# Rotated multi-head retention, attention pooling and a quantised gated MLP

A Trainium2 kernel in raw Bass, and a series of changes to it. Each change is traced through the code, then its result is given.

Each engine runs its own program, and hand-placed semaphore counts are the only order between them. Eight groups of 512 tokens pass through rotation, projections, decay-weighted products and a residual add into `x1`, which SP stores to `x1_dram`, raising `x1_out` by 16 per group. The pooled result is then quantised into `xq`, and four blocks of eleven 512-column tiles form the gated product `hid`, nine tiles per block by DVE and the two `LENT` tiles by Pool. `hid` is as large as `arena` and reuses the bytes of the earlier buffers, `x1` among them. A global maximum sets the scale for an int8 copy of `hid`, which the down projection turns into the output after `x1` is read back and added.

## The inputs

The reference program's inputs, by name, type and shape:

~~~text
x: float32 [64, 64, 256]
condB_deltat: float32 [64]
itok_B_0_2: int32 [64]
L0_cond_amplitudes: float32 [64]
L0_cond_frequencies: float32 [64]
L0_attn_W_qkv: float32 [768, 256]
L0_attn_W_o: float32 [256, 256]
L0_attn_log_gamma: float32 [16]
L0_cond2_W1: float32 [256, 64]
L0_cond2_b1: float32 [64]
L0_cond2_v: float32 [64]
L0_ffn_clip_x: float32 [1]
L0_ffn_clip_down: float32 [1]
L0_ffn_w_gate: float32 [704, 256]
L0_ffn_w_up: float32 [704, 256]
L0_ffn_w_down: float32 [256, 704]
~~~

## The kernel

This version passes the check below. Parts that the changes do not touch are left out, as marked.

~~~python
from contextlib import ExitStack
import numpy as np
import concourse.bass as bass
from concourse import mybir
ALU = mybir.AluOpType
ACT = mybir.ActivationFunctionType
AX = mybir.AxisListType
F32 = mybir.dt.float32
F32R = mybir.dt.float32r
BF16 = mybir.dt.bfloat16
I32 = mybir.dt.int32
I8 = mybir.dt.int8
RMAX = bass.bass_isa.ReduceOp.max
P = 128
B, S, D = 64, 64, 256
NH, DK = 16, 16
NA = 64
NI = 704
TOK = B * S
DC = D // P
HC = NH // DC
HW = D // 2
PP = 4
TG = PP * P
G = TOK // TG
NPAIR = TOK // P
IC = -(-NI // P)
LAST = IC - 1
IH = NI - LAST * P
TB = 1024
NB = TOK // TB
U = 2 * LAST + 1
LENT = (3, 7)
OWN = tuple(u for u in range(U) if u not in LENT)
TURN = [2 * i for i in range(LAST)] + [U - 1] + [2 * i + 1 for i in range(LAST)]
T_HALF = LAST + 1
T_LENT = (3, 4, 5)
QMAX = 127.0
LN_EPS = 1e-5
NEG = 1e30
TWO_PI = 2.0 * np.pi
# ... lines 42 to 44 left out
ROUND = 1.5 * 2.0**23
RSQRT_SEED = float(0x5F3759DF)
NEWTON = 3
def build(nc, x, deltat, kinds, amp, freq, w_qkv, w_o, log_gamma, w1, b1, v, clip_x, clip_down, w_gate, w_up, w_down, out):
    x_g = x.rearrange("b s d -> (b s) d").rearrange("(g p q) d -> g q p d", p=PP, q=P)
    out_c = out.rearrange("b s d -> (b s) d").rearrange("(n k q) d -> n q k d", k=2, q=P)
    x1_dram = nc.dram_tensor("x1_dram", [TOK, D], F32).ap()
    x1_g = x1_dram.rearrange("(g p q) d -> g q p d", p=PP, q=P)
    x1_c = x1_dram.rearrange("(n k q) d -> n q k d", k=2, q=P)
    with ExitStack() as ctx:
        def sb(name, shape, dt=F32):
            return ctx.enter_context(nc.sbuf_tensor(name, shape, dt))
        def sem(name):
            return ctx.enter_context(nc.semaphore(name))
        bank = [ctx.enter_context(nc.psum_tensor(f"bank{i}", [P, 512], F32)) for i in range(8)]
        arena = sb("arena", [P, NB * U * 512])
        at = [0]
        def carve(n):
            at[0] += n
            return arena[:, at[0] - n:at[0]]
        qblk = carve(DC * HC * TG).rearrange("p (c h t) -> p c h t", c=DC, h=HC)
        vpad = carve(PP * 2 * 512).rearrange("p (n b k) -> p n b k", n=PP, b=2)
        dec = carve(4 * 512).rearrange("p (i k) -> p i k", i=4)
        kT = carve(DC * TG).rearrange("p (c t) -> p c t", c=DC)
        ksq = carve(DC * TG).rearrange("p (c k) -> p c k", c=DC)
# ... lines 70 to 81 left out
        def raw(rows, cols, dt=F32):
            n = rows * cols * (1 if dt == I8 else 4) // 4
            at_raw[0] += n
            return pooled[:, at_raw[0] - n:at_raw[0]].bitcast(dt).rearrange("p (r d) -> p r d", r=rows)
        raw_qkv, raw_o = raw(3 * DC, D), raw(DC, D)
        raw_gu, raw_d = [raw(IC, D) for _ in range(2)], raw(DC, NI)
        gu_8, d_8 = [raw(IC, D, I8) for _ in range(2)], raw(DC, NI, I8)
        x1_in = pooled[:, 0:4 * 2 * D].rearrange("p (j k d) -> p j k d", j=4, k=2)
        fin = pooled[:, 4 * 2 * D:8 * 2 * D].rearrange("p (j k d) -> p j k d", j=4, k=2)
# ... lines 91 to 95 left out
        decay = early[:, NPAIR * S:NPAIR * S + NH * S].rearrange("p (h t) -> p h t", h=NH)
        half_n = NPAIR // 2
        mask_t = early[:, 3072:4096].rearrange("p (n l) -> p n l", n=half_n)
        xin = sb("xin", [P, PP, D])
        wT, wT_lo = sb("wT", [P, 3, DC, D], F32R), sb("wT_lo", [P, 3, DC, D], F32R)
# ... lines 101 to 103 left out
        w1_hi, w1_lo = sb("w1_hi", [P, DC, NA], F32R), sb("w1_lo", [P, DC, NA], F32R)
        b1_col = sb("b1_col", [NA, 1])
        v_col = sb("v_col", [NA, 1])
        v_rep = sb("v_rep", [P, S])
        gT = [sb(f"guT{i}", [P, DC, NI], BF16) for i in range(2)]
        gT5 = [sb(f"guT5{i}", [P, DC, 2, P], BF16) for i in range(2)]
        dT = sb("dT", [P, IC + 1, D], BF16)
        d_row = sb("d_row", [P, D])
        d_diag = sb("d_diag", [P, DC, P])
        ident = sb("ident", [P, P])
        identb = sb("identb", [P, P], BF16)
        ones = sb("ones", [P, P])
        hmask = sb("hmask", [P, HC])
        bmask = sb("bmask", [P, 2])
        dt_all = sb("dt_all", [P, NPAIR, 2])
        dt_b = sb("dt_b", [P, NPAIR])
        kind_i = sb("kind_i", [P, NPAIR, 2], I32)
        kind = sb("kind", [P, 2, NPAIR])
        f_col = sb("f_col", [P, 1])
        a_col = sb("a_col", [P, 1])
        ang = sb("ang", [P, 6, NPAIR])
        a_pow = sb("a_pow", [P, NPAIR])
        cs = sb("cs", [P, 2, NPAIR])
        cs_g = sb("cs_g", [P, 2, PP])
        lg = sb("lg", [P, 5, NH])
        clip = sb("clip", [P, 2])
        clip_s = sb("clip_s", [P, 3, 2])
        steps = sb("steps", [P, S])
        base = sb("base", [P, 5, S])
        cnt = sb("cnt", [P, NPAIR])
        var = sb("var", [P, DC, PP, HC])
        newton = sb("newton", [P, 3, DC * PP * HC])
        seed = sb("seed", [P, 1, DC * PP * HC], I32)
        rs_b = sb("rs_b", [P, 2, PP, NH])
        sm = sb("sm", [P, PP, S])
        ex = sb("ex", [P, PP, S])
        sm_c = sb("sm_c", [P, 4, PP])
        p_max = sb("p_max", [P, DC * G])
        x_sc = sb("x_sc", [P, 8])
        g_inv = sb("g_inv", [P, 2, IC])
        g_sc = sb("g_sc", [P, 2, IC])
        d_amax = sb("d_amax", [P, 3, DC])
        gu_x = sb("gu_x", [P, 2, IC])
        q8 = sb("q8", [P, 2, DC * 512], I8)
        silu = sb("silu", [P, 4, 512])
        early_ints = silu[:, :, :].rearrange("p u k -> p (u k)").bitcast(BF16)
        gu_ints = [early_ints[:, i * IC * D:(i + 1) * IC * D].rearrange("p (r d) -> p r d", r=IC) for i in range(2)]
        d_ints = sb("d_ints", [P, DC, NI], BF16)
        up = xin[:, :, :].rearrange("p n d -> p (n d)").rearrange("p (r k) -> p r k", r=2)
        q_a = silu[:, 3, :]
        h_max = sb("h_max", [P, NB, U])
        u_col = sb("u_col", [P, U])
        h_sc = sb("h_sc", [P, 8])
        k_col = sb("k_col", [P, IC])
        h8 = silu[:, :, :].rearrange("p u k -> p (u k)").bitcast(I8)[:, 0:U * 512].rearrange("p (u k) -> p u k", k=512)
        early_t = dec[:, 0:2, :].rearrange("p u k -> p (u k)").rearrange("p (n l) -> p n l", n=half_n)
        ld_qkv, ld_o, ld_lg, ld_trig, ld_amp, ld_small, ld_d = sem("ld_qkv"), sem("ld_o"), sem("ld_lg"), sem("ld_trig"), sem("ld_amp"), sem("ld_small"), sem("ld_d")
        ld_gu = [sem("ld_gate"), sem("ld_up")]
        xin_in, xres_in, x1_out = sem("xin_in"), sem("xres_in"), sem("x1_out")
        pool_c, dve_c, act_c = sem("pool_chain"), sem("dve_chain"), sem("act_chain")
        consts = sem("consts")
        base_ok = sem("base_ok")
        zeros = sem("zeros")
        kinds_f = sem("kinds_f")
        masks_on = sem("masks_on")
        xl_ok, x1l_ok, wl_ok, w1_ok = (sem(n) for n in ("xl_ok", "x1l_ok", "wl_ok", "w1_ok"))
        w_tr, w_ok, wk_ok = sem("w_tr"), sem("w_ok"), sem("wk_ok")
        ang_ok, trig_ok, pow_ok = sem("ang_ok"), sem("trig_ok"), sem("pow_ok")
        lg_abs, lg_exp, lg_one, lg_ln, lg_ok = (sem(n) for n in ("lg_abs", "lg_exp", "lg_one", "lg_ln", "lg_ok"))
        dec_arg, dec_exp, dec_ok = sem("dec_arg"), sem("dec_exp"), sem("dec_ok")
        g_sc_ok, d_sc_ok = sem("g_sc_ok"), sem("d_sc_ok")
        rot_c, rot_half, rot_done = sem("rot_chain"), sem("rot_half"), sem("rot_done")
        xT_tr, xT_ok = sem("xT_tr"), sem("xT_ok")
        k_mm, kT_ok, q_mm, qa_ok, q0_ok, q1_ok = (sem(n) for n in ("k_mm", "kT_ok", "q_mm", "qa_ok", "q0_ok", "q1_ok"))
        kn_tr, ksq_ok, v_mm, v_ok = sem("kn_tr"), sem("ksq_ok"), sem("v_mm"), sem("v_ok")
        attn_c, cond_c = sem("attn_chain"), sem("cond_chain")
        s_mm, dec_done, y_mm, yT_ok, o_mm, x1_done = (sem(n) for n in ("s_mm", "dec_done", "y_mm", "yT_ok", "o_mm", "x1_done"))
        x1T_tr, x1T_ok, w1_mm, tanh_ok, sv_mm = (sem(n) for n in ("x1T_tr", "x1T_ok", "w1_mm", "tanh_ok", "sv_mm"))
        s_sub, ex_ok, p_ok, p_tr, pT_ok, pl_mm, pl_cp, pl_ok = (sem(n) for n in ("s_sub", "ex_ok", "p_ok", "p_tr", "pT_ok", "pl_mm", "pl_cp", "pl_ok"))
        gu_int, gu_tr, gu_ok, d_int, d_tr, dT_ok, dg_ok, dr_mm, dr_ok = (
            sem(n) for n in ("gu_int", "gu_tr", "gu_ok", "d_int", "d_tr", "dT_ok", "dg_ok", "dr_mm", "dr_ok"))
        xm_ok, xm_all, xs_ok = sem("xm_ok"), sem("xm_all"), sem("xs_ok")
        q8_ok, xq_ok, xq0_ok, g_mm, u_mm, silu_ok = (sem(n) for n in ("q8_ok", "xq_ok", "xq0_ok", "g_mm", "u_mm", "silu_ok"))
        up_ok, h_ok, hl_ok = sem("up_ok"), sem("h_ok"), sem("hl_ok")
        hm_done, hm_ok, hm_all, hs_ok = sem("hm_done"), sem("hm_ok"), sem("hm_all"), sem("hs_ok")
        h80_ok = sem("h80_ok")
        h8_ok, hq_ok, d_mm, sc_ok = (sem(n) for n in ("h8_ok", "hq_ok", "d_mm", "sc_ok"))
        fin_ok = [sem(f"fin_ok{j}") for j in range(4)]
        x1_in_ok = [sem(f"x1_in_ok{j}") for j in range(4)]
        out_ok = [sem(f"out_ok{j}") for j in range(4)]
        block = ctx.enter_context(nc.Block())
        W_ORDER = [1, 0, 2, 3]
        TRIG, SMALL = 16 * 3, 16 * 6
        S_SEQ = [(0, 0), (1, 0), (0, 1), (1, 1), (2, 0), (2, 1), (3, 0), (3, 1)]
        S_SLOT = [0, 1, 2, 3, 0, 2, 1, 3]
        S_BANK = [7, 6, 4, 5]
        S_LAST = [max(i for i, (q, _) in enumerate(S_SEQ) if q == p) for p in range(PP)]
        def allowed(engine, link, i, scratch):
            m = mask[:, half_n * i:half_n * i + half_n, :]
            def by_kind(k):
                return kind[:, k, half_n * i:half_n * i + half_n].unsqueeze(2).to_broadcast([P, half_n, S])
            def cols(k):
                return base[:, k, :].unsqueeze(1).to_broadcast([P, half_n, S])
            link(engine.tensor_tensor(m, by_kind(0), cols(3), ALU.mult))
            link(engine.tensor_tensor(scratch, by_kind(1), cols(4), ALU.mult))
            link(engine.tensor_tensor(m, m, scratch, ALU.add))
            return engine.tensor_tensor(m, m, cols(2), ALU.add)
        def own(n, u):
            return len(OWN) * n + OWN.index(u) + 1
        def lent(n, u):
            return len(LENT) * n + LENT.index(u) + 1
        def made(engine, n, u):
            if u in OWN:
                engine.wait_ge(h_ok, own(n, u))
            else:
                engine.wait_ge(hl_ok, lent(n, u))
        def before(u):
            return (u - 4, False) if u >= 4 else (max(v for v in range(U) if v % 4 == u), True)
        @block.sync
        def _(sp):
# ... lines 224 to 244 left out
            with sp.Fori(1, G) as g:
                sp.wait_ge(rot_done, g)
                sp.dma_start(xin[:, :, :], x_g[g]).then_inc(xin_in, 16)
                sp.wait_ge(x1_done, PP * g)
                sp.dma_start(x1_g[g - 1], x1[:, :, :]).then_inc(x1_out, 16)
                sp.dma_start(xres[:, :, :], x_g[g]).then_inc(xres_in, 16)
            sp.wait_ge(x1_done, PP * G)
            sp.dma_start(x1_g[G - 1], x1[:, :, :]).then_inc(x1_out, 16)
            sp.wait_ge(x1_out, 16 * G)
            sp.wait_ge(xq0_ok, 1)
            sp.wait_ge(xq_ok, 2 * NB - 1)
# ... lines 256 to 268 left out
        def _(pool):
            count = [0]
            def link(ins):
                count[0] += 1
                ins.then_inc(pool_c, 1)
                pool.wait_ge(pool_c, count[0])
# ... lines 275 to 296 left out
            def split_q(g):
                pool.wait_ge(qa_ok, g + 1)
                pool.tensor_tensor(qblk[:, 0, 0, :], q_a, hmask[:, 0:1].to_broadcast([P, TG]), ALU.mult).then_inc(q0_ok, 1)
                for h in range(1, HC):
                    pool.tensor_scalar(qblk[:, 0, h, :], q_a, hmask[:, h:h + 1], 1.0, ALU.mult, ALU.mult).then_inc(q0_ok, 1)
            def rotate(g):
                pool.tensor_copy(cs_g[:, :, :], cs[:, :, bass.ds(PP * g, PP)]).then_inc(rot_c, 1)
                pool.wait_ge(xin_in, 16 * g + 16)
                pool.wait_ge(rot_done, g)
                pool.wait_ge(xT_tr, DC * g)
                pool.wait_ge(rot_c, 5 * g - 4)
# ... lines 308 to 311 left out
                pool.wait_ge(rot_c, 5 * g - 2)
                pool.tensor_tensor(xrot[:, :, 0:HW], rot[:, 0, :, :], rot[:, 1, :, :], ALU.subtract).then_inc(rot_half, 1)
                pool.wait_ge(rot_half, g)
                pool.tensor_tensor(rot[:, 0, :, :], xin[:, :, 0:HW], s, ALU.mult).then_inc(rot_c, 1)
                pool.tensor_tensor(rot[:, 1, :, :], xin[:, :, HW:D], c, ALU.mult).then_inc(rot_c, 1)
                pool.wait_ge(rot_c, 5 * g)
                pool.tensor_tensor(xrot[:, :, HW:D], rot[:, 0, :, :], rot[:, 1, :, :], ALU.add).then_inc(rot_done, 1)
            for b in range(2):
                half = slice(S * b, S * b + S)
                link(pool.affine_select(out=base[half, 0, :], in_=base[half, 0, :], compare_op=ALU.is_ge, fill=0.0, base=0,
                                        pattern=[[-1, S]], channel_multiplier=1))
                link(pool.affine_select(out=base[half, 1, :], in_=base[half, 1, :], compare_op=ALU.is_ge, fill=0.0, base=0,
                                        pattern=[[1, S]], channel_multiplier=-1))
                link(pool.affine_select(out=base[half, 2, :], in_=base[half, 2, :], compare_op=ALU.not_equal, fill=0.0, base=0,
                                        pattern=[[1, S]], channel_multiplier=-1))
            pool.tensor_tensor(base[:, 3, :], base[:, 0, :], base[:, 2, :], ALU.subtract).then_inc(base_ok, 1)
            pool.tensor_tensor(base[:, 4, :], base[:, 1, :], base[:, 2, :], ALU.subtract).then_inc(base_ok, 1)
            pool.wait_ge(base_ok, 2)
            pool.wait_ge(dec_exp, 1)
            for b in range(2):
                half = slice(S * b, S * b + S)
                pool.affine_select(out=decay[half, :, :], in_=decay[half, :, :], compare_op=ALU.is_ge, fill=0.0, base=0,
                                   pattern=[[0, NH], [1, S]], channel_multiplier=-1).then_inc(dec_ok, 1)
                pool.wait_ge(dec_ok, b + 1)
            split_q(0)
            rest = slice(PP, NPAIR)
            link(pool.tensor_tensor(a_pow[:, rest], a_col[:, 0:1].to_broadcast([P, NPAIR - PP]), dt_b[:, rest], ALU.pow))
            pool.wait_ge(trig_ok, 2)
            link(pool.tensor_tensor(cs[:, 0, rest], a_pow[:, rest], ang[:, 5, rest], ALU.mult))
            link(pool.tensor_tensor(cs[:, 1, rest], a_pow[:, rest], ang[:, 4, rest], ALU.mult))
            rotate(1)
            pool.wait_ge(kinds_f, 2)
            allowed(pool, link, 0, mask_t).then_inc(masks_on, 1)
            with pool.Fori(1, G - 1) as g:
                split_q(g)
                rotate(g + 1)
            split_q(G - 1)
            pool.wait_ge(xm_ok, 1)
            pool.partition_all_reduce(x_sc[:, 1:2], x_sc[:, 0:1], P, RMAX).then_inc(xm_all, 1)
            pool.wait_ge(x1_out, 16 * G)
            with pool.Fori(0, NB) as n:
                for r, u in enumerate(LENT):
                    pool.wait_ge(up_ok, lent(n, u))
                    pool.tensor_tensor(hid[:, bass.ds(U * n + u, 1), :], up[:, r, :].unsqueeze(1), silu[:, u % 4, :].unsqueeze(1),
                                       ALU.mult).then_inc(hl_ok, 1)
            pool.wait_ge(hm_ok, 1)
            pool.partition_all_reduce(h_sc[:, 1:2], h_sc[:, 0:1], P, RMAX).then_inc(hm_all, 1)
            def add_up(n, tiles):
                for j in tiles:
                    pool.wait_ge(x1_in_ok[j], 16 * n + 16)
                    pool.wait_ge(sc_ok, 4 * n + j + 1)
                    pool.tensor_tensor(fin[:, j, :, :], fin[:, j, :, :], x1_in[:, j, :, :], ALU.add).then_inc(fin_ok[j], 1)
            with pool.Fori(0, NB - 1) as n:
                add_up(n, range(4))
            add_up(NB - 1, (0, 2))
        @block.scalar
        def _(act):
            act.wait_ge(lg_abs, 2)
            act.activation(lg[:, 2, :], lg[:, 1, :], ACT.Exp, scale=-1.0).then_inc(lg_exp, 1)
            act.wait_ge(lg_one, 1)
            act.activation(lg[:, 3, :], lg[:, 2, :], ACT.Ln).then_inc(lg_ln, 1)
            act.wait_ge(ang_ok, 2)
            act.activation(ang[:, 4, :], ang[:, 2, :], ACT.Sin).then_inc(trig_ok, 1)
            act.activation(ang[:, 5, :], ang[:, 3, :], ACT.Sin).then_inc(trig_ok, 1)
            def weights(s, dst):
                act.wait_ge(w_tr, W_ORDER.index(s) + 1)
                act.activation(dst, bank[s][:, :].rearrange("p (c d) -> p c d", c=DC), ACT.Copy).then_inc(w_ok, 1)
            weights(0, wT[:, 0, :, :])
            count = [0]
            def link(ins):
                count[0] += 1
                ins.then_inc(act_c, 1)
                act.wait_ge(act_c, count[0])
            def integers(raw, ints_8, ints, inv, signal):
                for r in range(raw.shape[1]):
                    ins = act.activation(ints_8[:, r, :], raw[:, r, :], ACT.Identity, scale=inv[:, r:r + 1])
                link(ins)
                act.activation(ints, ints_8, ACT.Copy).then_inc(signal, 1)
            def body(g, attn, cond, first=False):
# ... lines 391 to 425 left out
                def y_copy(p):
                    act.wait_ge(y_mm, PP * g + p + 1)
                    act.activation(yT[:, p % 2, :], bank[3 if p % 2 == 0 else 0][:, 0:D], ACT.Copy).then_inc(yT_ok, 1)
# ... lines 429 to 470 left out
            def quantize(i, k):
                act.activation(q8[:, k, :].rearrange("p (c t) -> p c t", c=DC), pooledT[:, :, bass.ds(512 * i, 512)],
                               ACT.Identity, scale=x_sc[:, 4:5]).then_inc(q8_ok, 1)
                act.wait_ge(q8_ok, i)
                act.activation(xq[:, :, bass.ds(512 * i, 512)], q8[:, k, :].rearrange("p (c t) -> p c t", c=DC),
                               ACT.Copy).then_inc(xq_ok, 1)
            act.activation(silu[:, 0, 0:1], f_col[:, :], ACT.Silu)
            act.wait_ge(xs_ok, 1)
            quantize(1, 1)
            def gates(n, first, last):
                for u in range(U):
                    act.wait_ge(g_mm, U * n + u + 1)
                    v, old = before(u)
                    if not (first and old):
                        made(act, n - 1 if old else n, v)
                    act.activation(silu[:, u % 4, :], bank[2 * (u % 4)][:, :], ACT.Silu,
                                   scale=gu_x[:, 0, u // 2:u // 2 + 1]).then_inc(silu_ok, 1)
                    if u in LENT:
# ... lines 489 to 502 left out
            def squeeze(n, first):
                for r, u in enumerate(TURN):
                    if first and r in T_LENT:
                        continue
                    if not first:
                        act.wait_ge(hq_ok, U * n + r + 1 - U)
                    act.activation(h8[:, r, :], hid[:, bass.ds(U * n + u, 1), :], ACT.Identity,
                                   scale=k_col[:, u // 2:u // 2 + 1]).then_inc(h8_ok, 1)
# ... lines 511 to 514 left out
        def _(pe):
# ... lines 516 to 529 left out
            def parts(o, n, hi, lo, w_hi, w_lo, low_ready, signal, stationary_w):
                def mm(w, x, k, start=False, stop=False):
                    return pe.matmul(o, w(k), x(k), start=start, stop=stop) if stationary_w else pe.matmul(o, x(k), w(k), start=start, stop=stop)
                for k in range(n):
                    mm(w_hi, hi, k, start=(k == 0))
                    mm(w_lo, hi, k)
                low_ready()
                for k in range(n):
                    last = mm(w_hi, lo, k, stop=(k == n - 1))
                if signal is not None:
                    last.then_inc(signal, 1)
# ... lines 541 to 555 left out
            def values(g, p):
# ... lines 557 to 561 left out
                for c in range(DC):
                    slot = S_SLOT[S_SEQ.index((p, c))]
                    for b in range(2):
                        for odd in range(2):
                            for hp in range(HC // 2):
                                at_v = (c * HC // 2 + hp) * 64 + odd * 32
                                last = pe.matmul(y[32 * hp:32 * hp + 32, c * P + b * S:c * P + b * S + S],
                                                 vpad[:, p, b, at_v:at_v + 32],
                                                 dec[:, slot, (2 * hp + odd) * S:(2 * hp + odd) * S + S],
                                                 start=(odd == 0), stop=(odd == 1))
                last.then_inc(y_mm, 1)
# ... lines 573 to 585 left out
            def pool_rows(c, k):
                o = bank[2 - k]
                for p in range(PP):
                    last = pe.matmul(o[:, p * P:p * P + P], x1[:, p, k * P:k * P + P], pT[:, p * P:p * P + P], start=True, stop=True)
                last.then_inc(pl_mm, 1)
            def body(g, attn, cond, first):
                c = g - 1
                if attn:
                    pe.wait_ge(rot_done, g + 1)
                    for k in range(DC):
                        if first and k == 1:
# ... lines 597 to 611 left out
                def low_x():
                    pe.wait_ge(xl_ok, DC * g + DC)
                def project_x(o, s, j, signal):
                    cols = slice(j * P, j * P + P)
                    parts(o, DC, lambda k: xT[:, k, :], lambda k: xT_lo[:, k, :], lambda k: wT[:, s, k, cols],
                          lambda k: wT_lo[:, s, k, cols], low_x, signal, True)
# ... lines 618 to 689 left out
            pe.wait_ge(d_int, 1)
            for k in range(IC):
                n = P if k < LAST else IH
                o = bank[0 if k < 4 else 3][:, :].bitcast(BF16)
# ... lines 694 to 700 left out
            for i in range(2):
                pe.wait_ge(gu_int, i + 1)
                for c in range(DC):
                    o = bank[4 + 2 * i + c][:, :].bitcast(BF16)
                    for k in range(IC):
                        n = P if k < LAST else IH
                        last = pe.transpose(o[:, k * P:k * P + n], gu_ints[i][0:n, k, c * P:c * P + P], identb[0:n, 0:n])
# ... lines 708 to 748 left out
            def down(n, first):
                for j in range(4):
# ... lines 751 to 754 left out
                    for r in range(2):
                        k = 2 * j + r
                        half, t = k // 4, (k % 4) * P
                        for i in range(IC):
                            u = 2 * i + half if i < LAST else U - 1
                            w = dT[:, i, :] if i < LAST else dT[:, LAST + half, :]
                            last = pe.matmul(bank[j][:, r * D:r * D + D], hid_q[:, bass.ds(U * n + u, 1), t:t + P], w,
                                             start=(i == 0), stop=(i == IC - 1))
                    last.then_inc(d_mm, 1)
            pe.wait_ge(h_ok, len(OWN) * NB)
# ... lines 765 to 770 left out
        def _(dve):
            count = [0]
            def link(ins):
                count[0] += 1
                ins.then_inc(dve_c, 1)
                dve.wait_ge(dve_c, count[0])
# ... lines 777 to 779 left out
            for i in range(2):
                dve.memset(gT5[i][:, :, :, :], 0.0).then_inc(dve_c, 1)
            dve.memset(dT[:, LAST:IC + 1, :], 0.0).then_inc(dve_c, 1)
            count[0] += 6
            dve.wait_ge(ld_lg, 16)
            dve.tensor_scalar(lg[:, 4, :], lg[:, 0, :], -1.0, None, ALU.mult).then_inc(lg_abs, 1)
            dve.wait_ge(lg_abs, 1)
            dve.tensor_tensor(lg[:, 1, :], lg[:, 4, :], lg[:, 0, :], ALU.max).then_inc(lg_abs, 1)
            dve.wait_ge(lg_exp, 1)
            dve.tensor_scalar(lg[:, 2, :], lg[:, 2, :], 1.0, None, ALU.add).then_inc(lg_one, 1)
            dve.wait_ge(ld_trig, TRIG)
            for b in range(2):
                ins = dve.tensor_copy(dt_b[S * b:S * b + S, :], dt_all[S * b:S * b + S, :, b])
            ins.then_inc(ang_ok, 1)
            dve.wait_ge(ang_ok, 1)
            link(dve.tensor_scalar(ang[:, 0, :], dt_b[:, :], f_col[:, 0:1], None, ALU.mult))
            link(dve.tensor_scalar(ang[:, 1, :], ang[:, 0, :], 1.0 / TWO_PI, ROUND, ALU.mult, ALU.add))
            link(dve.tensor_scalar(ang[:, 1, :], ang[:, 1, :], -ROUND, None, ALU.add))
            for part in (PI_1, PI_2, PI_3):
                link(dve.scalar_tensor_tensor(ang[:, 0, :], ang[:, 1, :], -part, ang[:, 0, :], ALU.mult, ALU.add))
            link(dve.tensor_scalar(ang[:, 2, :], ang[:, 0, :], 3.1415925, -3.1415925, ALU.min, ALU.max))
            link(dve.tensor_scalar(ang[:, 3, :], ang[:, 2, :], -1.0, None, ALU.mult))
            link(dve.tensor_tensor(ang[:, 3, :], ang[:, 3, :], ang[:, 2, :], ALU.min))
            dve.tensor_scalar(ang[:, 3, :], ang[:, 3, :], np.pi / 2, None, ALU.add).then_inc(ang_ok, 1)
            dve.wait_ge(pow_ok, 1)
            dve.wait_ge(trig_ok, 2)
            dve.tensor_tensor(cs[:, 0, 0:PP], a_pow[:, 0:PP], ang[:, 5, 0:PP], ALU.mult)
            link(dve.tensor_tensor(cs[:, 1, 0:PP], a_pow[:, 0:PP], ang[:, 4, 0:PP], ALU.mult))
            dve.wait_ge(xin_in, 16)
            cos, sin = (cs[:, i, 0:PP].unsqueeze(2).to_broadcast([P, PP, HW]) for i in range(2))
            left, right = xin[:, :, 0:HW], xin[:, :, HW:D]
            dve.tensor_tensor(rot[:, 0, :, :], left, cos, ALU.mult)
            dve.tensor_tensor(rot[:, 1, :, :], right, sin, ALU.mult).then_inc(dve_c, 1)
            dve.tensor_tensor(x1[:, :, 0:HW], left, sin, ALU.mult)
            dve.tensor_tensor(x1[:, :, HW:D], right, cos, ALU.mult).then_inc(dve_c, 1)
            count[0] += 2
            dve.wait_ge(dve_c, count[0] - 1)
            dve.tensor_tensor(xrot[:, :, 0:HW], rot[:, 0, :, :], rot[:, 1, :, :], ALU.subtract)
            dve.wait_ge(dve_c, count[0])
            dve.tensor_tensor(xrot[:, :, HW:D], x1[:, :, 0:HW], x1[:, :, HW:D], ALU.add).then_inc(rot_done, 1)
            dve.wait_ge(w_tr, 1)
            dve.wait_ge(rot_done, 1)
            centred = x1[:, 0:DC, :]
            link(dve.tensor_copy(centred, bank[1][:, :].rearrange("p (c d) -> p c d", c=DC)))
            heads = centred.rearrange("p c (h d) -> p (c h) d", d=DK)
            mean = newton[:, 0, 0:DC * NH]
            link(dve.tensor_reduce(mean, heads, AX.X, ALU.add))
            link(dve.tensor_scalar(mean, mean, 1.0 / DK, None, ALU.mult))
            link(dve.tensor_tensor(heads, heads, mean.unsqueeze(2).to_broadcast([P, DC * NH, DK]), ALU.subtract))
            dve.tensor_copy(wT[:, 1, :, :], centred).then_inc(wk_ok, 1)
            dve.wait_ge(wk_ok, 1)
            dve.tensor_tensor(wT_lo[:, 1, :, :], centred, wT[:, 1, :, :].bitcast(F32), ALU.subtract).then_inc(wk_ok, 1)
            def low_weights(i, s, hi, lo):
                dve.wait_ge(w_ok, i + 1)
                dve.tensor_tensor(lo, bank[s][:, :].rearrange("p (c d) -> p c d", c=DC), hi.bitcast(F32), ALU.subtract).then_inc(wl_ok, 1)
            low_weights(0, 0, wT[:, 0, :, :], wT_lo[:, 0, :, :])
            dve.wait_ge(consts, 1)
            link(dve.tensor_scalar(steps[:, :], steps[:, :], 0.0, None, ALU.max))
            dve.wait_ge(lg_ln, 1)
            link(dve.tensor_scalar(lg[:, 1, :], lg[:, 0, :], 0.0, None, ALU.min))
            link(dve.tensor_tensor(lg[:, 4, :], lg[:, 1, :], lg[:, 3, :], ALU.subtract))
            dve.tensor_tensor(decay, steps[:, :].unsqueeze(1).to_broadcast([P, NH, S]),
                              lg[:, 4, :].unsqueeze(2).to_broadcast([P, NH, S]), ALU.mult).then_inc(dec_arg, 1)
            def low_x(g):
                for k in range(DC):
                    dve.wait_ge(xT_ok, DC * g + k + 1)
                    dve.tensor_tensor(xT_lo[:, k, :], bank[k][:, :], xT[:, k, :].bitcast(F32), ALU.subtract).then_inc(xl_ok, 1)
            low_x(0)
            low_weights(1, 2, wT[:, 2, :, :], wT_lo[:, 2, :, :])
            def scales(raw, amax, inv, signal):
                link(dve.tensor_reduce(amax, raw, AX.X, ALU.max, apply_absolute_value=True))
                link(dve.tensor_scalar(amax, amax, 1.0 / QMAX, None, ALU.mult))
                dve.reciprocal(inv, amax).then_inc(signal, 1)
            for i in range(2):
                dve.wait_ge(ld_gu[i], 16 * 3)
                scales(raw_gu[i], g_sc[:, i, :], g_inv[:, i, :], g_sc_ok)
            dve.wait_ge(ld_d, 16)
            scales(raw_d, d_amax[:, 0, :], d_amax[:, 1, :], d_sc_ok)
            dve.tensor_scalar(d_diag[:, 0, :], ident[:, :], d_amax[:, 0, 0:1], None, ALU.mult)
            dve.tensor_scalar(d_diag[:, 1, :], ident[:, :], d_amax[:, 0, 1:2], None, ALU.mult).then_inc(dg_ok, 1)
            dve.wait_ge(ld_small, SMALL)
# ... lines 861 to 874 left out
            def decays(g, lo, hi):
                for i in range(lo, hi):
                    dve.wait_ge(s_mm, 2 * PP * g + i + 1)
                    c = S_SEQ[i][1]
                    dve.tensor_tensor(dec[:, S_SLOT[i], :], bank[S_BANK[i % 4]][:, :], decay[:, c * HC:c * HC + HC, :],
                                      ALU.mult).then_inc(dec_done, 1)
            def residual(g, p, first):
                dve.wait_ge(o_mm, PP * g + p + 1)
                if p == 0:
                    dve.wait_ge(xres_in, 16 * g + 16)
                    if not first:
                        dve.wait_ge(x1_out, 16 * g)
                dve.tensor_tensor(x1[:, p, :], bank[1 + p % 2][:, 0:D], xres[:, p, :], ALU.add).then_inc(x1_done, 1)
            A_LINKS = 2 + 1 + 2 + 3 * NEWTON + 2
            C_LINKS = 5
# ... lines 890 to 892 left out
                def step(ins):
                    done[0] += 1
                    ins.then_inc(attn_c, 1)
                    dve.wait_ge(attn_c, A_LINKS * g + done[0])
                def cstep(ins):
                    done[1] += 1
                    ins.then_inc(cond_c, 1)
                    dve.wait_ge(cond_c, C_LINKS * c + done[1])
# ... lines 901 to 948 left out
                if attn:
                    decays(g, 3, 8)
                    residual(g, 0, first)
                if cond:
                    for k in range(DC):
                        dve.wait_ge(pl_cp, DC * c + k + 1)
                        dve.tensor_reduce(p_max[:, bass.ds(DC * c + k, 1)], pooledT[:, k, bass.ds(TG * c, TG)], AX.X, ALU.max,
                                          apply_absolute_value=True).then_inc(pl_ok, 1)
                if attn:
                    for p in range(1, PP):
                        residual(g, p, first)
                assert done[0] in (0, A_LINKS) and done[1] in (0, C_LINKS)
            dve.wait_ge(dec_ok, 2)
            body(0, True, False, True)
            for c in range(DC):
                dve.wait_ge(gu_tr, c + 1)
                o = bank[4 + c][:, :].bitcast(BF16)
                dve.tensor_copy(gT[0][:, c, :], o[:, 0:NI]).then_inc(gu_ok, 1)
                for b in range(2):
                    dve.tensor_copy(gT5[0][:, c, b, IH * b:IH * b + IH], o[:, LAST * P:NI]).then_inc(gu_ok, 1)
            dve.wait_ge(dr_mm, 1)
            dve.tensor_copy(d_row[:, :], bank[2][:, 0:D]).then_inc(dr_ok, 1)
            dve.wait_ge(lg_exp, 2)
            link(dve.tensor_scalar(clip_s[:, 1, :], clip_s[:, 0, :], 1.0, QMAX, ALU.add, ALU.mult))
            link(dve.reciprocal(clip_s[:, 2, :], clip_s[:, 1, :]))
            dve.wait_ge(base_ok, 2)
            link(allowed(dve, link, 1, early_t))
            dve.wait_ge(masks_on, 1)
            link(dve.tensor_reduce(cnt[:, :], mask, AX.X, ALU.add))
            link(dve.tensor_scalar(mask, mask, -1.0, NEG, ALU.add, ALU.mult))
            with dve.Fori(1, G) as g:
                body(g, True, True, False)
            body(G, False, True, False)
            dve.wait_ge(pl_ok, DC * G)
            dve.tensor_reduce(x_sc[:, 0:1], p_max[:, :], AX.X, ALU.max).then_inc(xm_ok, 1)
            dve.wait_ge(xm_all, 1)
            link(dve.tensor_tensor(x_sc[:, 3:4], x_sc[:, 1:2], clip_s[:, 2, 0:1], ALU.mult))
            link(dve.reciprocal(x_sc[:, 4:5], x_sc[:, 3:4]))
            dve.tensor_scalar(gu_x[:, :, :], g_sc[:, :, :], x_sc[:, 3:4], None, ALU.mult).then_inc(xs_ok, 1)
            dve.wait_ge(x1_out, 16 * G)
            half_0 = q8[:, 0, :].rearrange("p (c t) -> p c t", c=DC)
            link(dve.tensor_scalar(half_0, pooledT[:, :, 0:512], x_sc[:, 4:5], None, ALU.mult))
            dve.tensor_copy(xq[:, :, 0:512], half_0).then_inc(xq0_ok, 1)
            dve.tensor_copy(u_col[:, 0:2 * LAST].rearrange("p (i o) -> p i o", o=2),
                            gu_x[:, 1, 0:LAST].unsqueeze(2).to_broadcast([P, LAST, 2]))
            link(dve.tensor_copy(u_col[:, U - 1:U], gu_x[:, 1, LAST:IC]))
            def largest(n, u):
                made(dve, n, u)
                dve.tensor_reduce(h_max[:, bass.ds(n, 1), u:u + 1], hid[:, bass.ds(U * n + u, 1), :], AX.X, ALU.max,
                                  apply_absolute_value=True).then_inc(hm_done, 1)
            LAG = 2
            def hidden(n):
                for u in range(U):
                    if u in OWN:
                        dve.wait_ge(silu_ok, U * n + u + 1)
                        dve.wait_ge(u_mm, U * n + u + 1)
                        dve.tensor_tensor(hid[:, bass.ds(U * n + u, 1), :], bank[2 * (u % 4) + 1][:, :].unsqueeze(1),
                                          silu[:, u % 4, :].unsqueeze(1), ALU.mult).then_inc(h_ok, 1)
                    if u >= LAG:
                        largest(n, u - LAG)
                for u in range(U - LAG, U):
                    largest(n, u)
            with dve.Fori(0, NB) as n:
                hidden(n)
            dve.wait_ge(hm_done, NB * U)
            link(dve.tensor_tensor(h_max[:, :, :], h_max[:, :, :], u_col[:, :].unsqueeze(1).to_broadcast([P, NB, U]), ALU.mult))
            dve.tensor_reduce(h_sc[:, 0:1], h_max[:, :, :].rearrange("p n u -> p (n u)"), AX.X, ALU.max).then_inc(hm_ok, 1)
            dve.wait_ge(hm_all, 1)
            link(dve.tensor_tensor(h_sc[:, 3:4], h_sc[:, 1:2], clip_s[:, 2, 1:2], ALU.mult))
            link(dve.reciprocal(h_sc[:, 4:5], h_sc[:, 3:4]))
            dve.tensor_scalar(k_col[:, :], gu_x[:, 1, :], h_sc[:, 4:5], None, ALU.mult).then_inc(hs_ok, 1)
            dve.wait_ge(hs_ok, 1)
            for r in T_LENT:
                u = TURN[r]
                dve.tensor_scalar(h8[:, r, :], hid[:, u, :], k_col[:, u // 2:u // 2 + 1], None, ALU.mult).then_inc(h80_ok, 1)
            link(dve.tensor_scalar(d_row[:, :], d_row[:, :], h_sc[:, 3:4], None, ALU.mult))
            def widen(n, lo, hi, first=False):
                for r in range(lo, hi):
                    if first and r in T_LENT:
                        dve.wait_ge(h80_ok, T_LENT.index(r) + 1)
                    else:
                        dve.wait_ge(h8_ok, (r + 1 - sum(q < r for q in T_LENT)) if first else U * n + r + 1 - len(T_LENT))
                    dve.tensor_copy(hid_q[:, bass.ds(U * n + TURN[r], 1), 0:512], h8[:, r, :].unsqueeze(1)).then_inc(hq_ok, 1)
            def scale(n, tiles, first=False, last=False):
                for j in tiles:
                    dve.wait_ge(d_mm, 4 * n + j + 1)
                    if not first:
                        dve.wait_ge(out_ok[j], 16 * n)
                    dve.tensor_tensor(fin[:, j, :, :], bank[j][:, :].rearrange("p (k d) -> p k d", k=2),
                                      d_row[:, :].unsqueeze(1).to_broadcast([P, 2, D]), ALU.mult).then_inc(sc_ok, 1)
                    if last and j % 2:
                        dve.wait_ge(sc_ok, 4 * n + j + 1)
                        dve.wait_ge(x1_in_ok[j], 16 * n + 16)
                        dve.tensor_tensor(fin[:, j, :, :], fin[:, j, :, :], x1_in[:, j, :, :], ALU.add).then_inc(fin_ok[j], 1)
# ... lines 1043 to 1053 left out
_INS = {"x": "x", "deltat": "condB_deltat", "kinds": "itok_B_0_2", "amp": "L0_cond_amplitudes", "freq": "L0_cond_frequencies",
# ... lines 1055 to 1057 left out
def kernel(**inputs):
# ... lines 1059 to 1064 left out
    for arg, name in _INS.items():
        a = _np.ascontiguousarray(inputs[name])
        arrays[f"in_{arg}"] = a
        args[arg] = nc.dram_tensor(f"in_{arg}", a.shape, _mybir.dt.from_np(a.dtype), kind="ExternalInput").ap()
    args["out"] = nc.dram_tensor("out_0", (B, S, D), F32, kind="ExternalOutput").ap()
# ... lines 1070 to 1073 left out
~~~

## The check

Each version is built for the chip and then run in the instruction-level simulator with its race detector on. The run must end, and the outputs must be finite and agree with the reference within bounds. A version can fail by a data race (a PSUM bank conflict among them), a semaphore race, a deadlock, NaN or inf, wrong values, a read of memory that it has not written, or a refusal by the build. The simulator fills memory that was never written with NaN and refuses most reads of bytes that still belong to an earlier tile.

## Change 1, to the kernel above

~~~diff
--- before.py
+++ after.py
@@ -348,7 +348,6 @@
             split_q(G - 1)
             pool.wait_ge(xm_ok, 1)
             pool.partition_all_reduce(x_sc[:, 1:2], x_sc[:, 0:1], P, RMAX).then_inc(xm_all, 1)
-            pool.wait_ge(x1_out, 16 * G)
             with pool.Fori(0, NB) as n:
                 for r, u in enumerate(LENT):
                     pool.wait_ge(up_ok, lent(n, u))
~~~

The change removes Pool's wait on `x1_out` between `partition_all_reduce` into `x_sc` and the loop that multiplies the `LENT` tiles into `hid`. Two things are to be checked: whether the `up_ok` wait still places Pool's writes to `hid` after the last DMA read of `x1`, and whether the matmuls behind `up_ok` start only after `xq0_ok`, which DVE signals after its own `x1_out` wait.

Pool's loop writes tiles `U * n + 3` and `U * n + 7` after `up_ok`, which counts ACT's turns 3 and 7 of each block. In turn 4 of block 0, `before(4)` gives `(0, False)`, so ACT runs `made(act, 0, 0)` and waits for `h_ok` at 1. DVE raises that count with its first product in `hidden`, and DVE's `dve.wait_ge(x1_out, 16 * G)`, 128, stands earlier in its program. ACT's turn 7 and every later block come behind turn 4, so Pool's writes from tile 7 on follow all eight transfers. Tile 3 of block 0 alone does not wait for turn 4. It covers columns 1536 to 2047 of `arena`, inside `qblk`, the first carve of 8192 columns, which `x1` does not touch.

On DVE, both `xq0_ok` and the first `h_ok` stand behind the same `x1_out` wait. The chain from `h_ok` through ACT to `up_ok` therefore carries the transfer's completion whatever PE starts early, and the order does not hang on any wait of PE's. The first place holds, and the second is not needed for it.

Verdict: it passes the check.

Result: the version passed the check.

## Change 2, on top of change 1

~~~diff
--- before.py
+++ after.py
@@ -984,7 +984,6 @@
             link(dve.tensor_tensor(x_sc[:, 3:4], x_sc[:, 1:2], clip_s[:, 2, 0:1], ALU.mult))
             link(dve.reciprocal(x_sc[:, 4:5], x_sc[:, 3:4]))
             dve.tensor_scalar(gu_x[:, :, :], g_sc[:, :, :], x_sc[:, 3:4], None, ALU.mult).then_inc(xs_ok, 1)
-            dve.wait_ge(x1_out, 16 * G)
             half_0 = q8[:, 0, :].rearrange("p (c t) -> p c t", c=DC)
             link(dve.tensor_scalar(half_0, pooledT[:, :, 0:512], x_sc[:, 4:5], None, ALU.mult))
             dve.tensor_copy(xq[:, :, 0:512], half_0).then_inc(xq0_ok, 1)
~~~

The change removes DVE's wait on `x1_out` between the `xs_ok` signal and the quantization of the first 512 columns of `pooledT`. Two things are to be checked: whether a remaining wait orders the last `x1_out` transfer before DVE's writes in `hidden` to bytes that `hid` shares with `x1`, and whether Pool's `LENT` writes to `hid` are ordered after that transfer too.

SP stores `x1` eight times, and each store adds 16 to `x1_out`, so the last one brings it to 128. DVE's highest wait on it is now in `residual`: `dve.wait_ge(x1_out, 16 * g)` with g up to 7, which is 112 and covers seven stores. `body(G, False, True, False)` runs no `residual`. After `xs_ok`, DVE waits for `silu_ok`, `u_mm`, `h_ok` and `hl_ok`, which count compute results; the eighth store raises none of them. SP's `sp.wait_ge(x1_out, 16 * G)` holds SP's own queue.

`hidden` nevertheless fills its share of 44 tiles, and 44 times 512 is all 22528 columns of `arena`. The printed carves take the first 16384, and `x1` lies past them, so a product in the last part of the loop writes its bytes.

Pool cannot lend the order. In the version it starts from, Pool's loop waits for `up_ok` alone, so with DVE's `x1_out` wait gone `hl_ok` says nothing of the eighth store. DVE's multiply into `hid` can overwrite `x1` while the eighth store still reads it, a data race.

Verdict: it fails with a data race.

Result: the version failed with a data race.

~~~text
RaceCondition: Single-core race (core 0)
WRITE(arena) without proper synchronization with prior op READ(arena) that updates x1_out to 128, but this WRITE only waited on x1_out >= 112. The prior op is SDMA packets on HWDGE queue of SP (qSPDynamicHW) engines 0,1,2,3,4,5,6,7,8,9,10,11,12,13,14,15 (#44 on engine 0).
Prior Instruction I-100 :  SP DMACopy wait:S[x1_done]>=32 out=[dt.float32@x1_dram_set+917504:[[256, 128], [32768, 4], [1, 256]]] in=[dt.float32@arena_set+17408:[[22528, 128], [256, 4], [1, 256]]] queue=qSPDynamicHW mode=Copy oob_is_err=True cce_op=AluOpType.bypass single_packet=False ant_dge_precooked=True  update:S[x1_out]+=16
[cut]
~~~

## Change 3, to the kernel above

~~~diff
--- before.py
+++ after.py
@@ -985,7 +985,6 @@
             link(dve.tensor_tensor(x_sc[:, 3:4], x_sc[:, 1:2], clip_s[:, 2, 0:1], ALU.mult))
             link(dve.reciprocal(x_sc[:, 4:5], x_sc[:, 3:4]))
             dve.tensor_scalar(gu_x[:, :, :], g_sc[:, :, :], x_sc[:, 3:4], None, ALU.mult).then_inc(xs_ok, 1)
-            dve.wait_ge(x1_out, 16 * G)
             half_0 = q8[:, 0, :].rearrange("p (c t) -> p c t", c=DC)
             link(dve.tensor_scalar(half_0, pooledT[:, :, 0:512], x_sc[:, 4:5], None, ALU.mult))
             dve.tensor_copy(xq[:, :, 0:512], half_0).then_inc(xq0_ok, 1)
~~~

The change removes DVE's wait on `x1_out` before it fills `half_0` and `xq`, while Pool's wait on the same semaphore stays. Two things are to be checked: whether every DVE write to `hid` over bytes of `x1` follows an `hl_ok` wait in `largest`, and whether `xq[:, :, 0:512]` and the `hid` tiles written before that wait lie clear of bytes the last `x1_out` transfer reads.

`hidden` runs its turns with `LAG = 2`. In block 0 DVE writes tiles 0, 1, 2, 4 and 5, and after tile 5 calls `largest(0, 3)`, whose `made` waits for `hl_ok` at `lent(0, 3)`, which is 1. Pool raises `hl_ok` only in the loop behind its own `pool.wait_ge(x1_out, 16 * G)`, 128, the count of all eight stores. Every DVE write after that wait is therefore behind the last read of `x1` by DMA.

The five earlier tiles end at column 3072 of `arena`. `qblk` holds columns 0 to 8191, and `carve` only moves forward, so `x1` is not under them. `half_0` is a view of `q8`, an SBUF tensor of its own.

`xq` keeps 4096 tokens for the products of four blocks, while the 44 tiles of `hid` fill all 22528 columns of `arena`, so it has no room there. ACT's `quantize(1, 1)` accordingly writes the neighbouring columns of `xq` behind `xs_ok`, which DVE raises ahead of the removed line. Nothing reaches `x1` early.

Verdict: it passes the check.

Result: the version passed the check.

## Change 4, on top of change 3

~~~diff
--- before.py
+++ after.py
@@ -348,7 +348,6 @@
             split_q(G - 1)
             pool.wait_ge(xm_ok, 1)
             pool.partition_all_reduce(x_sc[:, 1:2], x_sc[:, 0:1], P, RMAX).then_inc(xm_all, 1)
-            pool.wait_ge(x1_out, 16 * G)
             with pool.Fori(0, NB) as n:
                 for r, u in enumerate(LENT):
                     pool.wait_ge(up_ok, lent(n, u))
@@ -818,7 +817,6 @@
             dve.wait_ge(dve_c, count[0])
             dve.tensor_tensor(xrot[:, :, HW:D], x1[:, :, 0:HW], x1[:, :, HW:D], ALU.add).then_inc(rot_done, 1)
             dve.wait_ge(w_tr, 1)
-            dve.wait_ge(rot_done, 1)
             centred = x1[:, 0:DC, :]
             link(dve.tensor_copy(centred, bank[1][:, :].rearrange("p (c d) -> p c d", c=DC)))
             heads = centred.rearrange("p c (h d) -> p (c h) d", d=DK)
~~~

The change removes Pool's wait on `x1_out` before its `hid` loop and DVE's wait on `rot_done` before it copies `bank[1]` into `centred`. Two things are to be checked: whether some wait still orders the last DMA read of `x1` before the writes to `hid` that share its bytes, and whether the add into `xrot` finishes reading `x1` before `centred` overwrites it.

The eighth store of `x1` brings `x1_out` to 128. DVE's wait for it is already missing in the version it starts from, and the diff takes Pool's. What remains in the loops that write to `hid` is `silu_ok`, `u_mm`, `up_ok`, `h_ok` and `hl_ok`, counts of compute results that the store does not raise. This place is open, but that store needs `x1_done` at 32, long after the second place.

There, before `body(0, True, False, True)`, DVE puts two products into `x1`, waits for them on `dve_c`, and adds the halves of all 4 by 256 columns into `xrot[:, :, HW:D]`, raising `rot_done`. The next wait, `w_tr` at 1, counts PE's weight transposes. Then `tensor_copy` writes `centred`, which is `x1[:, 0:DC, :]`, 512 of the 1024 columns the add reads.

The `dve_c` wait stands in front of the add, so no wait left before the copy says that the add has finished. The Trainium skill, "VectorE: DVE Perf Modes", calls the flush between two DVE ops a start-to-start gap, not a data-visibility fence. The copy's write races with the add's read of `x1`.

Verdict: it fails with a data race.

Result: the version failed with a data race.

~~~text
RaceCondition: Single-core race (core 0)
WRITE(arena) without proper synchronization with prior op READ(arena) which is DVE instruction #29, but this WRITE is only synchronized with DVE instructions through #27.
Prior Instruction I-2352 : DVE TensorTensor wait:S[dve_chain]>=18 out=[dt.float32@arena_set+18560:[[22528, 128], [256, 4], [1, 128]]] in=[dt.float32@arena_set+17408:[[22528, 128], [256, 4], [1, 128]], dt.float32@arena_set+17536:[[22528, 128], [256, 4], [1, 128]]] op=AluOpType.add  update:S[rot_done]++1
Current Instruction I-2354 : DVE TensorCopy wait:S[w_tr]>=1 out=[dt.float32@arena_set+17408:[[22528, 128], [1, 512]]] in=[dt.float32@bank1_set:[[512, 128], [1, 512]]]  update:S[dve_chain]++1
~~~
